# A change to a kernel

A Trainium2 kernel in Tile for eight cores. Each change is traced through the code before it is run; then its result is given, and at the end why.

## The reference

~~~python
import numpy as np
import jax
import jax.numpy as jnp
def _softmax(x, axis=-1):
    return jax.nn.softmax(x, axis=axis)
def _gelu(x):
    return jax.nn.gelu(x, approximate=True)
def _silu(x):
    return jax.nn.silu(x)
def _sigmoid(x):
    return jax.nn.sigmoid(x)
def _layernorm(x, axis=-1, eps=1e-05):
    m = jnp.mean(x, axis=axis, keepdims=True)
    v = jnp.var(x, axis=axis, keepdims=True)
    return (x - m) / jnp.sqrt(v + eps)
def _scatter_add(tgt, idx, src, axis=0):
    return tgt.at[idx].add(src)
def _segment_sum(src, seg, n):
    return jax.ops.segment_sum(src, seg, n)
kernel_name = 'mk_perceiver_d1_seqx_r2_ac9f15'
def setup_float32(seed: int=0):
    np.random.seed(seed)
    _w = jnp.asarray
    def _rec_inputs():
        import jax
        import jax.numpy as jnp
        _rk = jax.random.key(0)
        x = -7.109e-05 + 0.9999 * jax.random.normal(jax.random.fold_in(_rk, 1), (1, 256, 2048), jnp.float32)
        _lenS = 256 - jax.random.randint(jax.random.fold_in(_rk, 7), (1,), 0, max(1, 256 // 4) + 1, jnp.int32)
        _lenS2 = 25088 - jax.random.randint(jax.random.fold_in(_rk, 8), (1,), 0, max(1, 25088 // 4) + 1, jnp.int32)
        _ctx_4096P = jax.random.normal(jax.random.fold_in(_rk, 11), (1, 16, 2048), jnp.float32)
        _ctx_4096c = jax.random.dirichlet(jax.random.fold_in(_rk, 511), 0.3 * jnp.ones((16,), jnp.float32), (1, 25088))
        _ctx_4096t = jnp.einsum('bsk,bkd->bsd', _ctx_4096c, _ctx_4096P)
        _ctx_4096t = _ctx_4096t * jax.lax.rsqrt(jnp.mean(jnp.square(_ctx_4096t)) + 1e-12) * 0.953939
        ctx_4096 = -0.00010331 + 0.999899 * (_ctx_4096t + 0.3 * jax.random.normal(jax.random.fold_in(_rk, 611), (1, 25088, 2048), jnp.float32))
        return (x, ctx_4096)
    x, ctx_4096 = _rec_inputs()
    def _L0_xattn_setup():
        import jax, jax.numpy as jnp
        import numpy as np
        key = jax.random.key(0)
        k1, k2 = jax.random.split(key)
        B, Lq, Lk, D = (16, 512, 1024, 2048)
        query = jax.random.normal(k1, (B, Lq, D), dtype=jnp.float32)
        key_t = jax.random.normal(k2, (B, Lk, D), dtype=jnp.float32)
        return {'query': query, 'key': key_t}
    _L0_xattn_all = _L0_xattn_setup()
    _L0_xattn_in = {k: v for k, v in _L0_xattn_all.items() if k in ()}
    del _L0_xattn_all
    def _L0_attn_setup():
        import jax, jax.numpy as jnp
        import numpy as np
        EMB = 2048
        HEADS = 32
        SCALE = 4
        D = EMB // HEADS
        HKV = HEADS // SCALE
        B, S = (2, 1024)
        key = jax.random.key(0)
        ks = jax.random.split(key, 7)
        std = 0.02
        return {'x': jax.random.normal(ks[0], (B, S, EMB), jnp.float32), 'Wq': jax.random.normal(ks[1], (EMB, D, HEADS), jnp.float32) * std, 'bq': jnp.zeros((D, HEADS), jnp.float32), 'Wk': jax.random.normal(ks[2], (EMB, D, HKV), jnp.float32) * std, 'bk': jnp.zeros((D, HKV), jnp.float32), 'Wv': jax.random.normal(ks[3], (EMB, D, HKV), jnp.float32) * std, 'bv': jnp.zeros((D, HKV), jnp.float32)}
    _L0_attn_all = _L0_attn_setup()
    _L0_attn_in = {k: v for k, v in _L0_attn_all.items() if k in ('Wq', 'bq', 'Wk', 'bk', 'Wv', 'bv')}
    del _L0_attn_all
    def _L0_ffn_setup():
        import jax, jax.numpy as jnp
        import numpy as np
        BATCH, TOK, DIM, OUT = (4, 1024, 2048, 2048)
        E, R, TOP_K = (8, 16, 2)
        SCALING = 16.0 / R
        key = jax.random.key(0)
        ks = jax.random.split(key, 6)
        return {'x': jax.random.normal(ks[0], (BATCH, TOK, DIM), dtype=jnp.float32), 'W_base': jax.random.normal(ks[1], (OUT, DIM), dtype=jnp.float32) / np.sqrt(DIM), 'b_base': jax.random.normal(ks[2], (OUT,), dtype=jnp.float32) * 0.01, 'W_gate': jax.random.normal(ks[3], (E, DIM), dtype=jnp.float32) * 0.01, 'A': jax.random.normal(ks[4], (E, R, DIM), dtype=jnp.float32) / np.sqrt(DIM), 'B': jax.random.normal(ks[5], (OUT, OUT // OUT * R * 0 + R), dtype=jnp.float32)[None].repeat(E, 0) * 0.0 + jax.random.normal(ks[5], (E, OUT, R), dtype=jnp.float32) * 0.02}
    _L0_ffn_all = _L0_ffn_setup()
    _L0_ffn_in = {k: v for k, v in _L0_ffn_all.items() if k in ('W_base', 'b_base', 'W_gate', 'A', 'B')}
    del _L0_ffn_all
    return {'x': x, 'ctx_4096': ctx_4096, 'L0_attn_Wq': _L0_attn_in['Wq'], 'L0_attn_bq': _L0_attn_in['bq'], 'L0_attn_Wk': _L0_attn_in['Wk'], 'L0_attn_bk': _L0_attn_in['bk'], 'L0_attn_Wv': _L0_attn_in['Wv'], 'L0_attn_bv': _L0_attn_in['bv'], 'L0_ffn_W_base': _L0_ffn_in['W_base'], 'L0_ffn_b_base': _L0_ffn_in['b_base'], 'L0_ffn_W_gate': _L0_ffn_in['W_gate'], 'L0_ffn_A': _L0_ffn_in['A'], 'L0_ffn_B': _L0_ffn_in['B']}
def reference_float32(x, ctx_4096, L0_attn_Wq, L0_attn_bq, L0_attn_Wk, L0_attn_bk, L0_attn_Wv, L0_attn_bv, L0_ffn_W_base, L0_ffn_b_base, L0_ffn_W_gate, L0_ffn_A, L0_ffn_B):
    import jax
    import jax.numpy as jnp
    def _L0_xattn_ref(query, key):
        import jax, jax.numpy as jnp
        import numpy as np
        a = jnp.einsum('bqd,bkd->bqk', query, key)
        e = jax.nn.softmax(a, axis=-1)
        c = jnp.einsum('bqk,bkd->bqd', e, key)
        return c
    def _L0_attn_ref(x, Wq, bq, Wk, bk, Wv, bv):
        import jax, jax.numpy as jnp
        import numpy as np
        EMB = 2048
        HEADS = 32
        SCALE = 4
        D = EMB // HEADS
        HKV = HEADS // SCALE
        B, S = (2, 1024)
        q = jnp.einsum('bse,edh->bsdh', x, Wq) + bq
        k = jnp.einsum('bse,edh->bsdh', x, Wk) + bk
        v = jnp.einsum('bse,edh->bsdh', x, Wv) + bv
        k = jnp.repeat(k, SCALE, axis=-1)
        v = jnp.repeat(v, SCALE, axis=-1)
        scores = jnp.einsum('bsdh,bseh->bsde', q, k) / np.float32(np.sqrt(D))
        attn = jax.nn.softmax(scores, axis=-1)
        out = jnp.einsum('bsde,bseh->bsdh', attn, v)
        return out.reshape(x.shape[:-1] + (EMB,))
    def _L0_ffn_ref(x, W_base, b_base, W_gate, A, B):
        import jax, jax.numpy as jnp
        import numpy as np
        BATCH, TOK, DIM, OUT = (4, 1024, 2048, 2048)
        E, R, TOP_K = (8, 16, 2)
        SCALING = 16.0 / R
        result = jnp.einsum('bnd,od->bno', x, W_base) + b_base
        logits = jnp.einsum('bnd,ed->bne', x, W_gate)
        probs = jax.nn.softmax(logits.astype(jnp.float32), axis=-1)
        top_p, top_i = jax.lax.top_k(probs, TOP_K)
        top_p = top_p / jnp.sum(top_p, axis=-1, keepdims=True)
        top_p = top_p.astype(x.dtype)
        route_w = jnp.sum(jax.nn.one_hot(top_i, E, dtype=x.dtype) * top_p[..., None], axis=-2)
        h = jnp.einsum('bnd,erd->bner', x, A)
        hw = h * route_w[..., None]
        delta = jnp.einsum('bner,eor->bno', hw, B)
        return result + delta * SCALING
    x = x + _L0_xattn_ref(_layernorm(x, axis=-1), ctx_4096)
    x = x + _L0_attn_ref(_layernorm(x, axis=-1), L0_attn_Wq, L0_attn_bq, L0_attn_Wk, L0_attn_bk, L0_attn_Wv, L0_attn_bv)
    x = x + _L0_ffn_ref(_layernorm(x, axis=-1), L0_ffn_W_base, L0_ffn_b_base, L0_ffn_W_gate, L0_ffn_A, L0_ffn_B)
    return x
_drawn_inputs = setup_float32
def setup_float32(seed=0):
    import zlib
    import numpy as np
    out = dict(_drawn_inputs(seed))
    spreads = {'L0_attn_bq': (0.0, 0.8), 'L0_attn_bk': (0.0, 0.8), 'L0_attn_bv': (0.0, 0.8)}
    factors = {'L0_ffn_b_base': 8.0}
    for name, (base, spread) in spreads.items():
        noise = np.random.default_rng([zlib.crc32(name.encode()), seed]).standard_normal(out[name].shape)
        drawn = base * np.exp(spread * noise) if base else spread * noise
        out[name] = jnp.asarray(drawn.astype(out[name].dtype))
    for name, factor in factors.items():
        out[name] = (out[name] * factor).astype(out[name].dtype)
    return out
def setup_inputs():
    return {k: jnp.asarray(v).astype(jnp.bfloat16) for k, v in setup_float32(0).items()}
def reference(**inputs):
    out = reference_float32(**{k: v.astype(jnp.float32) for k, v in inputs.items()})
    return jax.tree.map(lambda v: v.astype(jnp.bfloat16), out)
~~~

## The kernel

This version passes the check below. Parts that the changes do not touch are left out, as marked.

~~~python
import concourse.bass as bass
import concourse.tile as tile
from concourse import mybir
bf = mybir.dt.bfloat16
f32 = mybir.dt.float32
u32 = mybir.dt.uint32
AF = mybir.ActivationFunctionType
ALU = mybir.AluOpType
AX = mybir.AxisListType
G8 = [list(range(8))]
ALL = ("core_a", "core_b", "hbm")
def input_shard_spec():
    return {
        "ctx_4096": (None, ALL, None),
        "L0_attn_Wq": (ALL, None, None),
        "L0_ffn_W_base": (ALL, None),
        "L0_ffn_b_base": (ALL,),
        "L0_ffn_B": (None, ALL, None),
    }
CT = 4096
T0 = 25 * CT
T1 = T0 + 9 * CT
QT = T1 + 8 * CT
P0O = QT + 32768
CONST = P0O + 4352
WC = 392
def kernel(tc, ins, outs):
# ... lines 28 to 35 left out
    wqs_loc = nc.dram_tensor("wqs_loc", [128, 1024], bf)
    wqs_all = nc.dram_tensor("wqs_all", [1024, 1024], bf)
    with tc.sbuf_pool(name="big", bufs=1) as sp, tc.psum_pool(name="ps", bufs=1) as pp, tc.manual_schedule(engines={mybir.EngineType.Activation, mybir.EngineType.Pool, mybir.EngineType.SP, mybir.EngineType.DVE, mybir.EngineType.PE}):
        cnt = [0]
        def st(shape, dt, off):
            cnt[0] += 1
            return sp.tile(shape, dt, name=f"s{cnt[0]}", offset=off)
        def pt(shape, dt, bank):
            cnt[0] += 1
            return pp.tile(shape, dt, name=f"p{cnt[0]}", offset=bank * 2048)
        coff = [CONST]
        def const(shape, dt):
            n = 1
            for s in shape[1:]:
                n *= s
            nb = n * mybir.dt.size(dt)
            o = coff[0]
            coff[0] += (nb + 31) // 32 * 32
            return st(shape, dt, o)
        ident = const([128, 128], bf)
# ... lines 56 to 76 left out
        def load_ctx(t):
            ct[t] = st([128, 2048], bf, t * CT)
            if t < 24:
                nc.sync.dma_start(out=ct[t][:], in_=ctx[0, t * 128:(t + 1) * 128, :])
            else:
                nc.sync.dma_start(out=ct[t][0:64, :], in_=ctx[0, 3072:3136, :])
        xo = st([32, 2048], bf, 17 * CT)
        sel = const([128, 16], bf)
# ... lines 85 to 90 left out
        nc.sync.dma_start(out=xo[:], in_=x[0, bass.ds(pid * 32, 32), :])
        nc.sync.dma_start(out=sel[:], in_=ident[:, bass.ds(pid * 16, 16)])
        for t in range(8, 17):
            load_ctx(t)
        def own_x_T(bank):
            ps = pt([128, 16, 32], bf, bank)
            for t in range(16):
                nc.tensor.transpose(ps[:, t, :], xo[:].rearrange("p (m t) -> p t m", t=16)[:, t], ident[0:32, 0:32])
            nc.scalar.copy(xmT[:], ps[:])
        def rsqrt(y, v, hv, a):
            i32 = mybir.dt.int32
            n = y.shape[1]
            nc.vector.tensor_scalar(out=y.bitcast(i32), in0=v.bitcast(i32), scalar1=-0.5, scalar2=float(0x5F3759DF), op0=ALU.mult, op1=ALU.add)
            nc.vector.tensor_scalar(out=hv, in0=v, scalar1=-0.5, scalar2=None, op0=ALU.mult)
            for _ in range(3):
                for c in range(n):
                    k = slice(c, c + 1)
                    nc.vector.scalar_tensor_tensor(out=a[:, k], in0=y[:, k], scalar=hv[:, k], in1=y[:, k], op0=ALU.mult, op1=ALU.mult)
                nc.vector.scalar_tensor_tensor(out=y, in0=a, scalar=1.5, in1=y, op0=ALU.add, op1=ALU.mult)
        qT = st([128, 2, 64, 128], bf, QT)
        def x_center(h):
            scr = st([128, 2048], bf, (22 + h) * CT)
            a, b = (1024, 2048)
            s = xst[:, h]
            nc.vector.reduce_sum(out=s[:, 0:1], in_=xt[h][:, 0:a], axis=AX.X)
            nc.scalar.activation(out=scr[:, a:b], in_=xt[h][:, a:b], func=AF.Copy, accum_out=s[:, 1:2])
            nc.vector.tensor_tensor(out=s[:, 2:3], in0=s[:, 0:1], in1=s[:, 1:2], op=ALU.add)
            nc.vector.tensor_scalar(out=s[:, 2:3], in0=s[:, 2:3], scalar1=1.0 / 2048, scalar2=None, op0=ALU.mult)
            nc.vector.tensor_scalar(out=xt[h][:], in0=xt[h][:], scalar1=s[:, 2:3], scalar2=None, op0=ALU.subtract)
            xT = st([128, 1024], f32, (20 + h) * CT)
            nc.vector.transpose(xT[:], xt[h][:].bitcast(f32))
            return xT, scr
        def x_var(h, scr):
            s = xst[:, h]
            nc.scalar.activation(out=scr[:], in_=xt[h][:], func=AF.Square, accum_out=s[:, 3:4])
        def x_rstd(h):
            s = xst[:, h]
            nc.vector.tensor_scalar(out=s[:, 4:5], in0=s[:, 3:4], scalar1=1.0 / 2048, scalar2=1e-5, op0=ALU.mult, op1=ALU.add)
            rsqrt(s[:, 6:7], s[:, 4:5], s[:, 0:1], s[:, 1:2])
            nc.vector.tensor_scalar(out=s[:, 7:8], in0=s[:, 6:7], scalar1=-1.0, scalar2=None, op0=ALU.mult)
        def q_round(h, c, xT, bank, n_dve):
            ps = pt([128, 4, 512], f32, bank)
            xb = xT[:].bitcast(bf)
# ... lines 134 to 145 left out
        T = [None] * 3
        P = [None] * 3
        poff = [P0O, T0 + 8 * CT, T1]
        def do_T(b, k):
            if T[b] is None:
                T[b] = st([128, len(blocks[b]), 2048], bf, toff[b])
            t = blocks[b][k]
            n = 64 if t == 24 else 128
            nc.vector.transpose(T[b][0:n, k, :].bitcast(f32), ct[t][0:n, :].bitcast(f32))
# ... lines 155 to 191 left out
        def tail_sum(h):
            nc.vector.tensor_tensor(out=la[:, h, 0:1], in0=la[:, h, 0:1], in1=sm[:, h, 15:16], op=ALU.add)
# ... lines 194 to 212 left out
        def prep_wq():
            wq = st([128, 2, 2048], bf, T1 + CT)
            qt = [st([128, 512], f32, T1 + 3 * CT + i * 2048) for i in range(2)]
            ws = st([128, 1024], bf, T1 + 7 * CT + 2048)
            for c in range(2):
                nc.sync.dma_start(out=wq[:, c], in_=Wq.rearrange("(p a) d h -> a p (d h)", a=2)[c])
            for c in range(2):
                v = wq[:, c].rearrange("p (x r) -> p x r", r=4)
                for k in range(2):
                    nc.gpsimd.tensor_tensor(out=qt[k][:], in0=v[:, :, 2 * k], in1=v[:, :, 2 * k + 1], op=ALU.add)
                nc.gpsimd.tensor_tensor(out=ws[:, c * 512:(c + 1) * 512], in0=qt[0][:], in1=qt[1][:], op=ALU.add)
            return ws
# ... lines 225 to 270 left out
        PT = st([128, 25, 256], bf, T1 + CT)
        dgs = st([128, 2, 2, 128], bf, T1 + CT + 12800)
        def alphas(h):
            nc.scalar.activation(out=al[:, h, 0:2], in_=mr[:, h, 0:2], func=AF.Exp, bias=sm[:, h, 3:4], scale=xst[:, h, 6:7])
            for b in range(2):
                nc.vector.tensor_scalar(out=dgs[:, h, b], in0=ident[:], scalar1=al[:, h, b:b + 1], scalar2=None, op0=ALU.mult)
            nc.vector.tensor_tensor(out=sm[:, h, 8:10], in0=la[:, h, 0:2], in1=al[:, h, 0:2], op=ALU.mult)
            nc.vector.tensor_tensor(out=sm[:, h, 8:9], in0=sm[:, h, 8:9], in1=sm[:, h, 9:10], op=ALU.add)
            nc.vector.tensor_tensor(out=mlx[:, h, 1:2], in0=sm[:, h, 8:9], in1=la[:, h, 2:3], op=ALU.add)
            nc.vector.tensor_scalar(out=mlx[:, h, 0:1], in0=sm[:, h, 3:4], scalar1=-1.0, scalar2=None, op0=ALU.mult)
# ... lines 281 to 296 left out
        with tc.collective(replica_groups=G8, shared_outs=[wqs_all[:]], sems=1) as cc:
            inc = cc.remote_dma_broadcast_einops(wqs_all[:].rearrange("a b -> (a b)"), wqs_loc[:].rearrange("a b -> (a b)"),
                                                 remote_sem=cc.sems[0], repeat="R c -> S (R c)")
            cc.wait_inc(cc.sems[0], inc, acquire=[wqs_all[:]])
        qk(2, 1, 24, 43)
        for k in range(7):
# ... lines 303 to 307 left out
        with tc.collective(replica_groups=G8, shared_outs=[mla[:]], sems=1) as cc:
            inc = cc.remote_dma_broadcast_einops(mla[:], mlx[:].rearrange("p h k -> p (h k)"), remote_sem=cc.sems[0],
                                                 repeat="R p f -> S p R f")
            cc.wait_inc(cc.sems[0], inc, acquire=[mla[:]])
        ct_t = [ct[blocks[b][k]] for (b, k) in order]
        acc = {}
        def pv(t, lo, hi, n0=0, n1=25):
            if t not in acc:
                acc[t] = pt([128, 256], f32, t % 4)
            for n in range(n0, n1):
                m = 64 if n == 24 else 128
                nc.tensor.matmul(acc[t][:, lo:hi], lhsT=ct_t[n][0:m].rearrange("k (m t) -> k t m", t=16)[:, t],
                                 rhs=PT[0:m, n, lo:hi], start=(n == 0), stop=(n == 24))
# ... lines 321 to 328 left out
        mo = [P0O + 512]
        def misc(shape, dt):
            n = mybir.dt.size(dt)
            for v in shape[1:]:
                n *= v
            o = mo[0]
            mo[0] += (n + 31) // 32 * 32
            assert mo[0] <= CONST
            return st(shape, dt, o)
# ... lines 338 to 342 left out
        maskf = misc([128, 32], f32)
# ... lines 344 to 346 left out
        ones1 = misc([1, 128], bf)
# ... lines 348 to 356 left out
        nc.vector.reciprocal(out=gs[:, :, 19], in_=gs[:, :, 18])
# ... lines 358 to 365 left out
        W = st([128, 3, 16, 512], bf, T1 + CT + 12800)
        bo = [T0]
        def phb(shape, dt, at=None):
            n = mybir.dt.size(dt)
            for v in shape[1:]:
                n *= v
            o = bo[0] if at is None else at
            if at is None:
                bo[0] += (n + 31) // 32 * 32
                assert bo[0] <= T1 + CT
            return st(shape, dt, o)
        recvs = [phb([128, 3, 8, 32], bf) for _ in range(5)] + [phb([128, 1, 8, 32], bf)]
        xs = phb([128, 2, 32], f32)
        def recv(t):
            return recvs[t // 3][:, t % 3]
        x1all = phb([128, 16, 8, 32], bf)
        G = phb([128, 256], f32)
        x12 = phb([128, 16, 2, 32], f32)
        x1b = phb([128, 16, 32], bf)
        SG = bo[0]
# ... lines 386 to 407 left out
        def wsums(t):
            if t not in (4, 7, 10, 13):
                return
            c = (t - 4) // 3
            src = wbn[:, c] if c < 3 else gn[:]
            o = fs[c] = phb([128 if c < 3 else 8, 5, 128], bf, T0 + 1536 * c)
            with nc.allow_low_precision(reason="sums of 4 and 16 bf16 weights, accumulated in fp32"):
                nc.vector.tensor_reduce(out=o[:, 0:4], in_=src.rearrange("p (m g r) -> p g m r", g=4, r=4), axis=AX.X, op=ALU.add)
                nc.vector.tensor_reduce(out=o[:, 4], in_=o[:, 0:4].rearrange("p g m -> p m g"), axis=AX.X, op=ALU.add)
        stp = pt([128, 2, 32], f32, 5)
        def evac(t):
            nc.vector.tensor_tensor(out=send[t % 3][:].rearrange("p s t -> p (s t)"), in0=acc[t][:], in1=G[:], op=ALU.mult)
        def combine(t):
            a = x12[:, t, 0]
            nc.vector.tensor_reduce(out=a, in_=recv(t).rearrange("p r t -> p t r"), axis=AX.X, op=ALU.add)
            nc.vector.tensor_tensor(out=a, in0=a, in1=xmT[:, t], op=ALU.add)
            if t == 15:
                nc.vector.tensor_tensor(out=x12[:, t, 1], in0=a, in1=a, op=ALU.mult)
            nc.scalar.copy(x1b[:, t], a)
            if t < 15:
                nc.scalar.activation(out=x12[:, t, 1], in_=a, func=AF.Square)
        def accum(t):
            if t == 1:
                nc.vector.tensor_tensor(out=xs[:], in0=x12[:, 0], in1=x12[:, 1], op=ALU.add)
            elif t > 1:
                nc.vector.tensor_tensor(out=xs[:], in0=xs[:], in1=x12[:, t], op=ALU.add)
        def stats(src, first):
            nc.tensor.matmul(stp[:].rearrange("p a t -> p (a t)"), lhsT=ones[:], rhs=src.rearrange("p a t -> p (a t)"),
                             start=first, stop=not first)
        pj = pt([128, 3, 2, 64], f32, 6)
        cs = pt([128, 3, 2, 64], f32, 7)
        def proj(dst, src, t):
            for cg in range(4):
                nc.tensor.matmul(dst[32 * cg:32 * cg + 32], lhsT=src,
                                 rhs=W[:, :, t].rearrange("p s (d g) -> p s g d", g=8)[:, :, 2 * cg:2 * cg + 2],
                                 start=(t == 0), stop=(t == 15), tile_position=(0, 32 * cg))
        def bc_x1(cc, t, sem):
            return cc.remote_dma_broadcast_einops(x1all[:, t], x1b[:, t], remote_sem=sem, repeat="R p t -> S p R t")
        with tc.collective(replica_groups=G8, shared_outs=[r[:] for r in recvs] + [x1all[:]], sems=18) as cc:
            agi = 0
            for t in range(16):
# ... lines 449 to 451 left out
                inc = cc.remote_dma_broadcast_einops(recv(t), send[t % 3][:], remote_sem=cc.sems[t],
                                                     rearrange="R p S f -> S p R f")
                cc.wait_inc(cc.sems[t], inc, acquire=[recv(t)])
                if t >= 1:
                    combine(t - 1)
# ... lines 457 to 462 left out
            combine(15)
            cc.wait_inc(cc.sems[16], agi, acquire=[x1all[:, 0:15]])
            inc = bc_x1(cc, 15, cc.sems[17])
            cc.wait_inc(cc.sems[17], inc, acquire=[x1all[:, 15:16]])
        for t in range(13):
            proj(cs, onesb[:], t)
# ... lines 469 to 474 left out
        fo = [0]
        def tmp(shape, dt):
            n = mybir.dt.size(dt)
            for v in shape[1:]:
                n *= v
            o = fo[0]
            fo[0] += (n + 31) // 32 * 32
            assert fo[0] <= T0
            return st(shape, dt, o)
        bbr = tmp([1, 256], bf)
        nc.sync.dma_start(out=bbr[:], in_=bb.rearrange("(o f) -> o f", o=1))
        wt = tmp([128, 16, WC], bf)
        wsum = tmp([128, 6, WC], bf)
        bt = tmp([128, 256], bf)
        def ffn_T(k):
            ps = pt([128, 2, WC], bf, (4, 5, 7)[k % 3])
            n = 2 if k < 10 else 1
            for i in range(n):
                t = 2 * k + i
                for c in range(3):
                    src = wbn[:, c].rearrange("p (m t) -> p t m", t=16)[:, t] if k < 8 else fs[c][:, t - 16]
                    nc.tensor.transpose(ps[:, i, c * 128:(c + 1) * 128], src, ident[:])
                src = gn[:].rearrange("p (m t) -> p t m", t=16)[:, t] if k < 8 else fs[3][:, t - 16]
                nc.tensor.transpose(ps[:, i, 384:392], src, ident[0:8, 0:8])
            o = wt[:, 2 * k:2 * k + n] if k < 8 else wsum[:, 2 * k - 16:2 * k - 16 + n]
            nc.scalar.copy(o, ps[:, 0:n])
        st1 = tmp([128, 2, 32], f32)
        s1 = tmp([128, 8], f32)
# ... lines 503 to 513 left out
        QK = tmp([128, 2, 2, 64], bf)
        Vd = tmp([128, 2, 2, 64], bf)
        def fix(a, b):
            nc.vector.scalar_tensor_tensor(out=yf[:, a:b], in0=csb[:, a:b], scalar=s1[:, 2:3], in1=pj[:, a:b], op0=ALU.mult, op1=ALU.add)
            nc.vector.scalar_tensor_tensor(out=QK[:] if a == 0 else Vd[:, :, 0], in0=yf[:, a:b] if a == 0 else yf[:, 2],
                                           scalar=s1[:, 5:6], in1=biasB[:, a:b] if a == 0 else biasB[:, 2],
                                           op0=ALU.mult, op1=ALU.add)
        Qm = tmp([128, 2, 32, 64], bf)
        def qmask(t0, t1, eng):
            if eng is nc.scalar:
                for t in range(t0, t1):
                    eng.activation(out=Qm[:, :, t], in_=QK[:, 0], func=AF.Copy, scale=maskf[:, t:t + 1])
            else:
                n = t1 - t0
                eng.tensor_tensor(out=Qm[:, :, t0:t1], in0=QK[:, 0].unsqueeze(2).to_broadcast([128, 2, n, 64]),
                                  in1=mask[:, t0:t1].unsqueeze(1).unsqueeze(3).to_broadcast([128, 2, n, 64]), op=ALU.mult)
        fix(0, 2)
        qmask(0, 8, nc.vector)
        qmask(8, 15, nc.scalar)
        qmask(15, 23, nc.gpsimd)
        qmask(23, 32, nc.vector)
        fix(2, 3)
        nc.vector.tensor_scalar(out=st2[:], in0=stp[:], scalar1=16.0, scalar2=None, op0=ALU.mult)
        for k in range(6):
            ffn_T(k)
        VT1 = tmp([128, 9, 32], bf)
        nc.gpsimd.memset(VT1[:, 8], 1.0)
        nc.scalar.copy(Vd[:, :, 1], Vd[:, :, 0])
        S = [pt([128, 8, 64], f32, 2), pt([128, 8, 64], f32, 3)]
        smx = tmp([128, 16], f32)
        Sx = tmp([128, 16, 64], f32)
        Pa = tmp([128, 16, 64], bf)
        PTm = tmp([128, 8, 256], bf)
        def scores(c):
            for pr in range(8):
                for g in range(2):
                    p = 8 * c + pr
                    nc.tensor.matmul(S[c][:, pr], lhsT=Qm[:, g, 2 * p:2 * p + 2].rearrange("p t d -> p (t d)"), rhs=QK[:, 1, g],
                                     start=(g == 0), stop=(g == 1))
        def smax(c):
            r = slice(8 * c, 8 * c + 8)
            nc.vector.tensor_reduce(out=smx[:, r], in_=S[c][:], axis=AX.X, op=ALU.max)
            nc.vector.tensor_tensor(out=Sx[:, r], in0=S[c][:], in1=smx[:, r].unsqueeze(2).to_broadcast([128, 8, 64]), op=ALU.subtract)
            nc.scalar.activation(out=Pa[:, r], in_=Sx[:, r], func=AF.Exp, scale=0.125)
        def p_trans(k):
            ps = pt([128, 2, 256], f32, k)
            for i in range(2):
                q = 2 * k + i
                nc.tensor.matmul(ps[:, i].rearrange("p (m u) -> p m u", u=2), lhsT=Pa[:, 2 * q:2 * q + 2].rearrange("p a e -> p (a e)"),
                                 rhs=ident[:].unsqueeze(2).to_broadcast([128, 128, 2]), start=True, stop=True)
            if k % 2:
                nc.vector.tensor_copy(PTm[:, 2 * k:2 * k + 2], ps[:])
            else:
                nc.scalar.copy(PTm[:, 2 * k:2 * k + 2], ps[:])
        fa = pt([128, 2, 256], f32, 4)
        fh = pt([128, 2, 136], f32, 7)
        def ffn_a(lhs, rhs, first):
            for h in range(2):
                nc.tensor.matmul(fa[:, h], lhsT=lhs[:, 4 * h:4 * h + 4].rearrange("p r t -> p (r t)"), rhs=rhs[:, 0:256],
                                 start=first and h == 0, stop=False)
        def ffn_h(lhs, rhs, first, last):
            for h in range(2):
                nc.tensor.matmul(fh[:, h], lhsT=lhs[:, 4 * h:4 * h + 4].rearrange("p r t -> p (r t)"), rhs=rhs[:, 256:392],
                                 start=first and h == 0, stop=last and h == 1)
        def ffn_x(t0, t1):
            for t in range(t0, t1):
                ffn_a(x1all[:, t], wt[:, t], t == 0)
                ffn_h(x1all[:, t], wt[:, t], t == 0, False)
        scores(0)
        scores(1)
        vps = pt([128, 2, 128], bf, 6)
        for g in range(2):
            nc.tensor.transpose(vps[:, g], Vd[:, g].rearrange("p u e -> p (u e)"), ident[:])
        smax(0)
        for k in (6, 7):
            ffn_T(k)
        smax(1)
        for k in (8, 9, 10):
            ffn_T(k)
        p_trans(0)
        p_trans(1)
        nc.vector.tensor_copy(VT1[:, 0:8].rearrange("p (c g) t -> p g c t", g=2), vps[:].rearrange("p g (c t) -> p g c t", t=32))
        bps = pt([128, 256], bf, 6)
        for c in range(2):
            nc.tensor.transpose(bps[:, c * 128:(c + 1) * 128], bn[:, c].rearrange("p e r -> p (e r)"), ident[:])
        ffn_x(0, 2)
        p_trans(2)
        p_trans(3)
        nc.scalar.copy(bt[:], bps[:])
        ffn_x(2, 4)
        O = [pt([128, 16, 9], f32, 0), pt([128, 16, 9], f32, 1)]
        for q in range(8):
            for t2 in range(2):
                for hf in range(2):
                    nc.tensor.matmul(O[hf][:, 2 * q + t2], lhsT=PTm[64 * hf:64 * hf + 64, q, t2 * 128:t2 * 128 + 128],
                                     rhs=VT1[64 * hf:64 * hf + 64, :, 4 * q + 2 * hf + t2], start=True, stop=True)
        rec = tmp([128, 2, 16], f32)
        Oa = tmp([128, 2, 16, 4], f32)
        us = tmp([128, 4, 2, 32], f32)
        Ob = tmp([128, 4, 32], f32)
        pay = tmp([128, 4, 32], bf)
        pst = tmp([128, 2, 32], f32)
        Oall = tmp([128, 4, 8, 32], bf)
        sall = tmp([128, 2, 8, 32], f32)
        nm = tmp([128, 8, 32], bf)
        xr = tmp([128, 4, 32], f32)
        nc.gpsimd.tensor_tensor(out=xr[:], in0=x12[:, 0:16:4, 0], in1=x12[:, 1:16:4, 0], op=ALU.add)
        for k in (2, 3):
            nc.gpsimd.tensor_tensor(out=xr[:], in0=xr[:], in1=x12[:, k:16:4, 0], op=ALU.add)
        nc.gpsimd.tensor_scalar(out=xr[:], in0=xr[:], scalar1=2.0, scalar2=None, op0=ALU.mult)
        for hf in range(2):
            nc.vector.reciprocal(out=rec[:, hf], in_=O[hf][:, :, 8])
        for hf in range(2):
            nc.vector.tensor_scalar(out=Oa[:, hf], in0=O[hf][:, :, 0:4], scalar1=hm[:, 0:1], scalar2=None, op0=ALU.mult)
        for hf in range(2):
            nc.vector.scalar_tensor_tensor(out=Oa[:, hf], in0=O[hf][:, :, 4:8], scalar=hm[:, 1:2], in1=Oa[:, hf], op0=ALU.mult, op1=ALU.add)
        for hf in range(2):
            nc.vector.tensor_tensor(out=Ob[:].rearrange("p g (q f u) -> p f g q u", q=8, f=2)[:, hf],
                                    in0=Oa[:, hf].rearrange("p (q u) g -> p g q u", u=2),
                                    in1=rec[:, hf].rearrange("p (q u) -> p q u", u=2).unsqueeze(1).to_broadcast([128, 4, 8, 2]), op=ALU.mult)
        nc.vector.tensor_copy(pay[:], Ob[:])
        nc.vector.scalar_tensor_tensor(out=us[:, :, 1], in0=Ob[:], scalar=4.0, in1=xr[:], op0=ALU.mult, op1=ALU.add)
        nc.scalar.mul(us[:, :, 0], Ob[:], 4.0)
        nc.vector.tensor_tensor(out=us[:, :, 1], in0=us[:, :, 1], in1=Ob[:], op=ALU.mult)
        sp2 = pt([128, 2, 32], f32, 5)
        nc.tensor.matmul(sp2[:].rearrange("p a t -> p (a t)"), lhsT=ones[:], rhs=st2[:].rearrange("p a t -> p (a t)"), start=True, stop=False)
        ffn_x(4, 9)
        for k in range(4):
            nc.tensor.matmul(sp2[:].rearrange("p a t -> p (a t)"), lhsT=ones[:], rhs=us[:, k].rearrange("p a t -> p (a t)"),
                             start=False, stop=(k == 3))
        m2 = tmp([128, 32], f32)
        nc.vector.tensor_scalar(out=pst[:, 0], in0=sp2[:, 0], scalar1=-1.0, scalar2=None, op0=ALU.mult)
        nc.vector.tensor_tensor(out=m2[:], in0=pst[:, 0], in1=pst[:, 0], op=ALU.mult)
        nc.vector.scalar_tensor_tensor(out=pst[:, 1], in0=sp2[:, 1], scalar=1e-5, in1=m2[:], op0=ALU.add, op1=ALU.subtract)
        with tc.collective(replica_groups=G8, shared_outs=[Oall[:], sall[:]], sems=2) as cc:
            inc = cc.remote_dma_broadcast_einops(Oall[:], pay[:], remote_sem=cc.sems[0], repeat="R p g t -> S p g R t")
            cc.wait_inc(cc.sems[0], inc, acquire=[Oall[:]])
            inc = cc.remote_dma_broadcast_einops(sall[:], pst[:], remote_sem=cc.sems[1], repeat="R p g t -> S p g R t")
            cc.wait_inc(cc.sems[1], inc, acquire=[sall[:]])
        ffn_x(9, 16)
        rp = pt([128, 2, 256], f32, 6)
        for h in range(2):
            nc.tensor.matmul(rp[:, h], lhsT=ones1[:], rhs=bbr[:], start=(h == 0), stop=False)
            for t in range(16):
                nc.tensor.matmul(rp[:, h].rearrange("p (m t) -> p t m", t=16)[:, t],
                                 lhsT=x1all[:, t, 4 * h:4 * h + 4].rearrange("p r t -> p (r t)"), rhs=sel[:], start=False, stop=False)
        for g in range(4):
            ffn_h(Oall[:, g], wsum[:, g], False, False)
        for g in range(4):
            ffn_a(Oall[:, g], wsum[:, g], False)
        nc.vector.tensor_copy(nm[:], sall[:, 0])
        rsp = pt([128, 2], f32, 2)
        for h in range(2):
            nc.tensor.matmul(rsp[:, h:h + 1], lhsT=sall[0:1, 1, 4 * h:4 * h + 4].rearrange("p r t -> p (r t)"), rhs=maskf[0:1, 0:1],
                             start=True, stop=True)
        ffn_h(nm[:], wsum[:, 4], False, True)
        ffn_a(nm[:], wsum[:, 4], False)
        for h in range(2):
            for g in range(4):
                nc.tensor.matmul(rp[:, h].rearrange("p (m g r) -> p g m r", g=4, r=4)[:, g],
                                 lhsT=Oall[:, g, 4 * h:4 * h + 4].rearrange("p r t -> p (r t)"),
                                 rhs=sel[:].unsqueeze(2).to_broadcast([128, 16, 4]), start=False, stop=(g == 3 and h == 1))
        rsw = tmp([128, 4, 2], f32)
        rs2 = rsw[:, 3]
        rsd = tmp([128, 2, 256], f32)
        io = tmp([128, 8], f32)
        for e in range(8):
            nc.gpsimd.memset(io[:, e:e + 1], float(e))
        nc.vector.tensor_copy(rsw[:, 0], rsp[:])
        rsqrt(rs2, rsw[:, 0], rsw[:, 1], rsw[:, 2])
        ga = tmp([128, 2, 16], f32)
        gi = tmp([128, 2, 8], u32)
        gx = tmp([128, 2, 2], f32)
        gr = tmp([128, 2, 2, 8], f32)
        gd = tmp([128, 8, 2], f32)
        nc.vector.tensor_copy(ga[:, :, 0:8], fh[:, :, 128:136])
        for h in range(2):
            nc.vector.max(out=ga[:, h, 8:16], in_=ga[:, h, 0:8])
        nc.vector.tensor_tensor(out=gd[:, 0], in0=ga[:, :, 9], in1=ga[:, :, 8], op=ALU.subtract)
        for h in range(2):
            nc.scalar.activation(out=gd[:, 2, h:h + 1], in_=gd[:, 0, h:h + 1], func=AF.Exp, scale=rs2[:, h:h + 1])
        for h in range(2):
            nc.vector.max_index(out=gi[:, h], in_max=ga[:, h, 8:16], in_values=ga[:, h, 0:8])
        nc.vector.tensor_copy(gx[:], gi[:, :, 0:2])
        nc.scalar.copy(rsd[:], rp[:])
        for h in range(2):
            nc.vector.tensor_scalar(out=gr[:, h, 0], in0=io[:], scalar1=gx[:, h, 0:1], scalar2=None, op0=ALU.is_equal)
            nc.vector.tensor_scalar(out=gr[:, h, 1], in0=io[:], scalar1=gx[:, h, 1:2], scalar2=gd[:, 2, h:h + 1], op0=ALU.is_equal, op1=ALU.mult)
        nc.vector.tensor_scalar(out=gd[:, 3], in0=gd[:, 2], scalar1=1.0, scalar2=None, op0=ALU.add)
        nc.vector.tensor_tensor(out=gr[:, :, 0], in0=gr[:, :, 0], in1=gr[:, :, 1], op=ALU.add)
        nc.vector.reciprocal(out=gd[:, 4], in_=gd[:, 3])
        hw = tmp([128, 2, 8, 16], bf)
        hwT = tmp([128, 2, 128], bf)
        hwp = pt([128, 2, 128], bf, 3)
        fin = [tmp([128, 256], bf) for _ in range(2)]
        og = [tmp([128, 8, 256], bf) for _ in range(2)]
        for h in range(2):
            nc.vector.scalar_tensor_tensor(out=hw[:, h], in0=fh[:, h, 0:128].rearrange("p (e r) -> p e r", r=16), scalar=gd[:, 4, h:h + 1],
                                           in1=gr[:, h, 0].unsqueeze(2).to_broadcast([128, 8, 16]), op0=ALU.mult, op1=ALU.mult)
        for h in range(2):
            nc.tensor.transpose(hwp[:, h], hw[:, h].rearrange("p e r -> p (e r)"), ident[:])
        nc.scalar.copy(hwT[:, 0], hwp[:, 0])
        nc.vector.tensor_copy(hwT[:, 1], hwp[:, 1])
        for h in range(2):
            nc.tensor.matmul(fa[:, h], lhsT=hwT[:, h], rhs=bt[:], start=False, stop=(h == 1))
        with tc.collective(replica_groups=G8, shared_outs=[og[0][:], og[1][:]], sems=2) as cc:
            for h in range(2):
                nc.vector.scalar_tensor_tensor(out=fin[h][:], in0=fa[:, h], scalar=rs2[:, h:h + 1], in1=rsd[:, h], op0=ALU.mult, op1=ALU.add)
                inc = cc.remote_dma_broadcast_einops(og[h][:], fin[h][:], remote_sem=cc.sems[h], repeat="R p f -> S p R f")
                cc.wait_inc(cc.sems[h], inc, acquire=[og[h][:]])
        for h in range(2):
            nc.sync.dma_start(out=out[0, 128 * h:128 * h + 128, :], in_=og[h][:].rearrange("p r f -> p (r f)"))
~~~

## The check

Each version is built for the chip and then run in the instruction-level simulator with its race detector on. The run must end, and the outputs must be finite and agree with the reference within bounds. A version can fail by a data race, a semaphore race, a deadlock, NaN or inf, wrong values, a read of memory that it has not written, or a refusal by the build. The simulator fills memory that was never written with NaN and refuses most reads of bytes that still belong to an earlier tile. Tile gives a tile its slot at its first write; tiles of one tag take their slots in the order in which the code first writes them, while other ready work may be reordered; a deadlock over slots is found when the kernel is built.

## Change 1, to the kernel above

~~~diff
--- before.py
+++ after.py
@@ -97,16 +97,18 @@
             for t in range(16):
                 nc.tensor.transpose(ps[:, t, :], xo[:].rearrange("p (m t) -> p t m", t=16)[:, t], ident[0:32, 0:32])
             nc.scalar.copy(xmT[:], ps[:])
-        def rsqrt(y, v, hv, a):
+        def rsqrt(y, v, a, u):
             i32 = mybir.dt.int32
-            n = y.shape[1]
+            cols = [slice(c, c + 1) for c in range(y.shape[1])]
             nc.vector.tensor_scalar(out=y.bitcast(i32), in0=v.bitcast(i32), scalar1=-0.5, scalar2=float(0x5F3759DF), op0=ALU.mult, op1=ALU.add)
-            nc.vector.tensor_scalar(out=hv, in0=v, scalar1=-0.5, scalar2=None, op0=ALU.mult)
-            for _ in range(3):
-                for c in range(n):
-                    k = slice(c, c + 1)
-                    nc.vector.scalar_tensor_tensor(out=a[:, k], in0=y[:, k], scalar=hv[:, k], in1=y[:, k], op0=ALU.mult, op1=ALU.mult)
-                nc.vector.scalar_tensor_tensor(out=y, in0=a, scalar=1.5, in1=y, op0=ALU.add, op1=ALU.mult)
+            for k in cols:
+                nc.vector.scalar_tensor_tensor(out=a[:, k], in0=y[:, k], scalar=v[:, k], in1=y[:, k], op0=ALU.mult, op1=ALU.mult)
+            nc.vector.scalar_tensor_tensor(out=y, in0=a, scalar=-3.0, in1=y, op0=ALU.add, op1=ALU.mult)
+            for k in cols:
+                nc.vector.scalar_tensor_tensor(out=a[:, k], in0=y[:, k], scalar=v[:, k], in1=y[:, k], op0=ALU.mult, op1=ALU.mult)
+            nc.vector.tensor_scalar(out=y, in0=y, scalar1=-0.01171875, scalar2=None, op0=ALU.mult)
+            nc.vector.scalar_tensor_tensor(out=u, in0=a, scalar=-40.0 / 3, in1=a, op0=ALU.add, op1=ALU.mult)
+            nc.vector.scalar_tensor_tensor(out=y, in0=u, scalar=80.0, in1=y, op0=ALU.add, op1=ALU.mult)
         qT = st([128, 2, 64, 128], bf, QT)
         def x_center(h):
             scr = st([128, 2048], bf, (22 + h) * CT)
@@ -486,8 +488,8 @@
         wt = tmp([128, 16, WC], bf)
         wsum = tmp([128, 6, WC], bf)
         bt = tmp([128, 256], bf)
-        def ffn_T(k):
-            ps = pt([128, 2, WC], bf, (4, 5, 7)[k % 3])
+        def ffn_T(k, bank):
+            ps = pt([128, 2, WC], bf, bank)
             n = 2 if k < 10 else 1
             for i in range(n):
                 t = 2 * k + i
@@ -529,16 +531,12 @@
                                   in1=mask[:, t0:t1].unsqueeze(1).unsqueeze(3).to_broadcast([128, 2, n, 64]), op=ALU.mult)
         fix(0, 2)
         qmask(0, 8, nc.vector)
-        qmask(8, 15, nc.scalar)
-        qmask(15, 23, nc.gpsimd)
-        qmask(23, 32, nc.vector)
+        qmask(21, 32, nc.gpsimd)
+        qmask(8, 21, nc.vector)
         fix(2, 3)
         nc.vector.tensor_scalar(out=st2[:], in0=stp[:], scalar1=16.0, scalar2=None, op0=ALU.mult)
-        for k in range(6):
-            ffn_T(k)
         VT1 = tmp([128, 9, 32], bf)
         nc.gpsimd.memset(VT1[:, 8], 1.0)
-        nc.scalar.copy(Vd[:, :, 1], Vd[:, :, 0])
         S = [pt([128, 8, 64], f32, 2), pt([128, 8, 64], f32, 3)]
         smx = tmp([128, 16], f32)
         Sx = tmp([128, 16, 64], f32)
@@ -561,58 +559,59 @@
                 q = 2 * k + i
                 nc.tensor.matmul(ps[:, i].rearrange("p (m u) -> p m u", u=2), lhsT=Pa[:, 2 * q:2 * q + 2].rearrange("p a e -> p (a e)"),
                                  rhs=ident[:].unsqueeze(2).to_broadcast([128, 128, 2]), start=True, stop=True)
-            if k % 2:
+            if k < 3:
                 nc.vector.tensor_copy(PTm[:, 2 * k:2 * k + 2], ps[:])
             else:
                 nc.scalar.copy(PTm[:, 2 * k:2 * k + 2], ps[:])
         fa = pt([128, 2, 256], f32, 4)
-        fh = pt([128, 2, 136], f32, 7)
-        def ffn_a(lhs, rhs, first):
+        hp = pt([32, 136], f32, 7)
+        def ffn_a(lhs, rhs, first, last=False):
             for h in range(2):
                 nc.tensor.matmul(fa[:, h], lhsT=lhs[:, 4 * h:4 * h + 4].rearrange("p r t -> p (r t)"), rhs=rhs[:, 0:256],
-                                 start=first and h == 0, stop=False)
+                                 start=first and h == 0, stop=last and h == 1)
         def ffn_h(lhs, rhs, first, last):
-            for h in range(2):
-                nc.tensor.matmul(fh[:, h], lhsT=lhs[:, 4 * h:4 * h + 4].rearrange("p r t -> p (r t)"), rhs=rhs[:, 256:392],
-                                 start=first and h == 0, stop=last and h == 1)
+            nc.tensor.matmul(hp[:], lhsT=lhs, rhs=rhs[:, 256:392], start=first, stop=last)
         def ffn_x(t0, t1):
             for t in range(t0, t1):
                 ffn_a(x1all[:, t], wt[:, t], t == 0)
-                ffn_h(x1all[:, t], wt[:, t], t == 0, False)
+                ffn_h(x1b[:, t], wt[:, t], t == 0, False)
+        for k in range(5):
+            ffn_T(k, (4, 5, 7)[k % 3])
         scores(0)
         scores(1)
         vps = pt([128, 2, 128], bf, 6)
         for g in range(2):
             nc.tensor.transpose(vps[:, g], Vd[:, g].rearrange("p u e -> p (u e)"), ident[:])
         smax(0)
-        for k in (6, 7):
-            ffn_T(k)
+        for k in (5, 6):
+            ffn_T(k, (4, 5, 7)[k % 3])
         smax(1)
-        for k in (8, 9, 10):
-            ffn_T(k)
         p_trans(0)
         p_trans(1)
         nc.vector.tensor_copy(VT1[:, 0:8].rearrange("p (c g) t -> p g c t", g=2), vps[:].rearrange("p g (c t) -> p g c t", t=32))
+        ffn_T(7, 5)
         bps = pt([128, 256], bf, 6)
         for c in range(2):
             nc.tensor.transpose(bps[:, c * 128:(c + 1) * 128], bn[:, c].rearrange("p e r -> p (e r)"), ident[:])
-        ffn_x(0, 2)
         p_trans(2)
         p_trans(3)
         nc.scalar.copy(bt[:], bps[:])
-        ffn_x(2, 4)
+        ffn_x(0, 4)
         O = [pt([128, 16, 9], f32, 0), pt([128, 16, 9], f32, 1)]
         for q in range(8):
             for t2 in range(2):
                 for hf in range(2):
                     nc.tensor.matmul(O[hf][:, 2 * q + t2], lhsT=PTm[64 * hf:64 * hf + 64, q, t2 * 128:t2 * 128 + 128],
                                      rhs=VT1[64 * hf:64 * hf + 64, :, 4 * q + 2 * hf + t2], start=True, stop=True)
+        for k in (8, 9, 10):
+            ffn_T(k, 2 + k % 2)
         rec = tmp([128, 2, 16], f32)
         Oa = tmp([128, 2, 16, 4], f32)
         us = tmp([128, 4, 2, 32], f32)
         Ob = tmp([128, 4, 32], f32)
         pay = tmp([128, 4, 32], bf)
         pst = tmp([128, 2, 32], f32)
+        nmo = tmp([128, 32], bf)
         Oall = tmp([128, 4, 8, 32], bf)
         sall = tmp([128, 2, 8, 32], f32)
         nm = tmp([128, 8, 32], bf)
@@ -621,6 +620,9 @@
         for k in (2, 3):
             nc.gpsimd.tensor_tensor(out=xr[:], in0=xr[:], in1=x12[:, k:16:4, 0], op=ALU.add)
         nc.gpsimd.tensor_scalar(out=xr[:], in0=xr[:], scalar1=2.0, scalar2=None, op0=ALU.mult)
+        io = tmp([32, 8], f32)
+        for e in range(8):
+            nc.gpsimd.memset(io[:, e:e + 1], float(e))
         for hf in range(2):
             nc.vector.reciprocal(out=rec[:, hf], in_=O[hf][:, :, 8])
         for hf in range(2):
@@ -637,88 +639,88 @@
         nc.vector.tensor_tensor(out=us[:, :, 1], in0=us[:, :, 1], in1=Ob[:], op=ALU.mult)
         sp2 = pt([128, 2, 32], f32, 5)
         nc.tensor.matmul(sp2[:].rearrange("p a t -> p (a t)"), lhsT=ones[:], rhs=st2[:].rearrange("p a t -> p (a t)"), start=True, stop=False)
-        ffn_x(4, 9)
+        ffn_x(4, 12)
         for k in range(4):
             nc.tensor.matmul(sp2[:].rearrange("p a t -> p (a t)"), lhsT=ones[:], rhs=us[:, k].rearrange("p a t -> p (a t)"),
                              start=False, stop=(k == 3))
+        ffn_x(12, 16)
+        for g in range(4):
+            ffn_h(pay[:, g], wsum[:, g], False, False)
         m2 = tmp([128, 32], f32)
+        sc = tmp([32, 32], f32)
+        s3 = tmp([32, 8], f32)
         nc.vector.tensor_scalar(out=pst[:, 0], in0=sp2[:, 0], scalar1=-1.0, scalar2=None, op0=ALU.mult)
+        nc.vector.tensor_copy(nmo[:], pst[:, 0])
         nc.vector.tensor_tensor(out=m2[:], in0=pst[:, 0], in1=pst[:, 0], op=ALU.mult)
         nc.vector.scalar_tensor_tensor(out=pst[:, 1], in0=sp2[:, 1], scalar=1e-5, in1=m2[:], op0=ALU.add, op1=ALU.subtract)
-        with tc.collective(replica_groups=G8, shared_outs=[Oall[:], sall[:]], sems=2) as cc:
+        ffn_h(nmo[:], wsum[:, 4], False, True)
+        nc.vector.scalar_tensor_tensor(out=sc[:], in0=pst[0:32, 1], scalar=1.0, in1=maskf[0:32], op0=ALU.mult, op1=ALU.mult, accum_out=s3[:, 0:1])
+        rsqrt(s3[:, 1:2], s3[:, 0:1], s3[:, 2:3], s3[:, 3:4])
+        hwa = tmp([128, 8, 32], bf)
+        hwT = tmp([128, 32], bf)
+        ga = tmp([32, 16], f32)
+        gi = tmp([32, 8], u32)
+        gx = tmp([32, 2], f32)
+        gr = tmp([32, 2, 8], f32)
+        gd = tmp([32, 8], f32)
+        hw = tmp([32, 8, 16], bf)
+        with tc.collective(replica_groups=G8, shared_outs=[Oall[:], sall[:], hwa[:]], sems=3) as cc:
             inc = cc.remote_dma_broadcast_einops(Oall[:], pay[:], remote_sem=cc.sems[0], repeat="R p g t -> S p g R t")
             cc.wait_inc(cc.sems[0], inc, acquire=[Oall[:]])
             inc = cc.remote_dma_broadcast_einops(sall[:], pst[:], remote_sem=cc.sems[1], repeat="R p g t -> S p g R t")
             cc.wait_inc(cc.sems[1], inc, acquire=[sall[:]])
-        ffn_x(9, 16)
-        rp = pt([128, 2, 256], f32, 6)
-        for h in range(2):
-            nc.tensor.matmul(rp[:, h], lhsT=ones1[:], rhs=bbr[:], start=(h == 0), stop=False)
-            for t in range(16):
-                nc.tensor.matmul(rp[:, h].rearrange("p (m t) -> p t m", t=16)[:, t],
-                                 lhsT=x1all[:, t, 4 * h:4 * h + 4].rearrange("p r t -> p (r t)"), rhs=sel[:], start=False, stop=False)
-        for g in range(4):
-            ffn_h(Oall[:, g], wsum[:, g], False, False)
-        for g in range(4):
-            ffn_a(Oall[:, g], wsum[:, g], False)
+            nc.vector.tensor_copy(ga[:, 0:8], hp[:, 128:136])
+            nc.vector.max(out=ga[:, 8:16], in_=ga[:, 0:8])
+            nc.vector.tensor_tensor(out=gd[:, 0:1], in0=ga[:, 9:10], in1=ga[:, 8:9], op=ALU.subtract)
+            nc.scalar.activation(out=gd[:, 1:2], in_=gd[:, 0:1], func=AF.Exp, scale=s3[:, 1:2])
+            nc.vector.max_index(out=gi[:], in_max=ga[:, 8:16], in_values=ga[:, 0:8])
+            nc.vector.tensor_copy(gx[:], gi[:, 0:2])
+            nc.vector.tensor_scalar(out=gr[:, 0], in0=io[:], scalar1=gx[:, 0:1], scalar2=None, op0=ALU.is_equal)
+            nc.vector.tensor_scalar(out=gr[:, 1], in0=io[:], scalar1=gx[:, 1:2], scalar2=gd[:, 1:2], op0=ALU.is_equal, op1=ALU.mult)
+            nc.vector.tensor_scalar(out=gd[:, 2:3], in0=gd[:, 1:2], scalar1=1.0, scalar2=None, op0=ALU.add)
+            nc.vector.tensor_tensor(out=gr[:, 0], in0=gr[:, 0], in1=gr[:, 1], op=ALU.add)
+            nc.vector.reciprocal(out=gd[:, 3:4], in_=gd[:, 2:3])
+            nc.vector.tensor_scalar(out=gr[:, 0], in0=gr[:, 0], scalar1=s3[:, 1:2], scalar2=None, op0=ALU.mult)
+            nc.vector.scalar_tensor_tensor(out=hw[:], in0=hp[:, 0:128].rearrange("p (e r) -> p e r", r=16), scalar=gd[:, 3:4],
+                                           in1=gr[:, 0].unsqueeze(2).to_broadcast([32, 8, 16]), op0=ALU.mult, op1=ALU.mult)
+            rp = pt([128, 2, 256], f32, 6)
+            for h in range(2):
+                nc.tensor.matmul(rp[:, h], lhsT=ones1[:], rhs=bbr[:], start=(h == 0), stop=False)
+                for t in range(16):
+                    nc.tensor.matmul(rp[:, h].rearrange("p (m t) -> p t m", t=16)[:, t],
+                                     lhsT=x1all[:, t, 4 * h:4 * h + 4].rearrange("p r t -> p (r t)"), rhs=sel[:], start=False, stop=False)
+            for g in range(4):
+                ffn_a(Oall[:, g], wsum[:, g], False)
+            for h in range(2):
+                for g in range(4):
+                    nc.tensor.matmul(rp[:, h].rearrange("p (m g r) -> p g m r", g=4, r=4)[:, g],
+                                     lhsT=Oall[:, g, 4 * h:4 * h + 4].rearrange("p r t -> p (r t)"),
+                                     rhs=sel[:].unsqueeze(2).to_broadcast([128, 16, 4]), start=False, stop=False)
+            hwp = pt([128, 32], bf, 3)
+            nc.tensor.transpose(hwp[:], hw[:].rearrange("p e r -> p (e r)"), ident[0:32, 0:32])
+            nc.vector.tensor_copy(hwT[:], hwp[:])
+            inc = cc.remote_dma_broadcast_einops(hwa[:], hwT[:], remote_sem=cc.sems[2], repeat="R p t -> S p R t")
+            cc.wait_inc(cc.sems[2], inc, acquire=[hwa[:]])
         nc.vector.tensor_copy(nm[:], sall[:, 0])
         rsp = pt([128, 2], f32, 2)
         for h in range(2):
             nc.tensor.matmul(rsp[:, h:h + 1], lhsT=sall[0:1, 1, 4 * h:4 * h + 4].rearrange("p r t -> p (r t)"), rhs=maskf[0:1, 0:1],
                              start=True, stop=True)
-        ffn_h(nm[:], wsum[:, 4], False, True)
-        ffn_a(nm[:], wsum[:, 4], False)
-        for h in range(2):
-            for g in range(4):
-                nc.tensor.matmul(rp[:, h].rearrange("p (m g r) -> p g m r", g=4, r=4)[:, g],
-                                 lhsT=Oall[:, g, 4 * h:4 * h + 4].rearrange("p r t -> p (r t)"),
-                                 rhs=sel[:].unsqueeze(2).to_broadcast([128, 16, 4]), start=False, stop=(g == 3 and h == 1))
+        ffn_a(nm[:], wsum[:, 4], False, True)
         rsw = tmp([128, 4, 2], f32)
         rs2 = rsw[:, 3]
-        rsd = tmp([128, 2, 256], f32)
-        io = tmp([128, 8], f32)
-        for e in range(8):
-            nc.gpsimd.memset(io[:, e:e + 1], float(e))
+        fs_ = tmp([128, 2, 256], f32)
         nc.vector.tensor_copy(rsw[:, 0], rsp[:])
         rsqrt(rs2, rsw[:, 0], rsw[:, 1], rsw[:, 2])
-        ga = tmp([128, 2, 16], f32)
-        gi = tmp([128, 2, 8], u32)
-        gx = tmp([128, 2, 2], f32)
-        gr = tmp([128, 2, 2, 8], f32)
-        gd = tmp([128, 8, 2], f32)
-        nc.vector.tensor_copy(ga[:, :, 0:8], fh[:, :, 128:136])
         for h in range(2):
-            nc.vector.max(out=ga[:, h, 8:16], in_=ga[:, h, 0:8])
-        nc.vector.tensor_tensor(out=gd[:, 0], in0=ga[:, :, 9], in1=ga[:, :, 8], op=ALU.subtract)
+            nc.scalar.activation(out=fs_[:, h], in_=fa[:, h], func=AF.Copy, scale=rs2[:, h:h + 1])
         for h in range(2):
-            nc.scalar.activation(out=gd[:, 2, h:h + 1], in_=gd[:, 0, h:h + 1], func=AF.Exp, scale=rs2[:, h:h + 1])
-        for h in range(2):
-            nc.vector.max_index(out=gi[:, h], in_max=ga[:, h, 8:16], in_values=ga[:, h, 0:8])
-        nc.vector.tensor_copy(gx[:], gi[:, :, 0:2])
-        nc.scalar.copy(rsd[:], rp[:])
-        for h in range(2):
-            nc.vector.tensor_scalar(out=gr[:, h, 0], in0=io[:], scalar1=gx[:, h, 0:1], scalar2=None, op0=ALU.is_equal)
-            nc.vector.tensor_scalar(out=gr[:, h, 1], in0=io[:], scalar1=gx[:, h, 1:2], scalar2=gd[:, 2, h:h + 1], op0=ALU.is_equal, op1=ALU.mult)
-        nc.vector.tensor_scalar(out=gd[:, 3], in0=gd[:, 2], scalar1=1.0, scalar2=None, op0=ALU.add)
-        nc.vector.tensor_tensor(out=gr[:, :, 0], in0=gr[:, :, 0], in1=gr[:, :, 1], op=ALU.add)
-        nc.vector.reciprocal(out=gd[:, 4], in_=gd[:, 3])
-        hw = tmp([128, 2, 8, 16], bf)
-        hwT = tmp([128, 2, 128], bf)
-        hwp = pt([128, 2, 128], bf, 3)
+            nc.tensor.matmul(rp[:, h], lhsT=hwa[:, 4 * h:4 * h + 4].rearrange("p r t -> p (r t)"), rhs=bt[:], start=False, stop=(h == 1))
         fin = [tmp([128, 256], bf) for _ in range(2)]
         og = [tmp([128, 8, 256], bf) for _ in range(2)]
-        for h in range(2):
-            nc.vector.scalar_tensor_tensor(out=hw[:, h], in0=fh[:, h, 0:128].rearrange("p (e r) -> p e r", r=16), scalar=gd[:, 4, h:h + 1],
-                                           in1=gr[:, h, 0].unsqueeze(2).to_broadcast([128, 8, 16]), op0=ALU.mult, op1=ALU.mult)
-        for h in range(2):
-            nc.tensor.transpose(hwp[:, h], hw[:, h].rearrange("p e r -> p (e r)"), ident[:])
-        nc.scalar.copy(hwT[:, 0], hwp[:, 0])
-        nc.vector.tensor_copy(hwT[:, 1], hwp[:, 1])
-        for h in range(2):
-            nc.tensor.matmul(fa[:, h], lhsT=hwT[:, h], rhs=bt[:], start=False, stop=(h == 1))
         with tc.collective(replica_groups=G8, shared_outs=[og[0][:], og[1][:]], sems=2) as cc:
             for h in range(2):
-                nc.vector.scalar_tensor_tensor(out=fin[h][:], in0=fa[:, h], scalar=rs2[:, h:h + 1], in1=rsd[:, h], op0=ALU.mult, op1=ALU.add)
+                nc.vector.tensor_tensor(out=fin[h][:], in0=rp[:, h], in1=fs_[:, h], op=ALU.add)
                 inc = cc.remote_dma_broadcast_einops(og[h][:], fin[h][:], remote_sem=cc.sems[h], repeat="R p f -> S p R f")
                 cc.wait_inc(cc.sems[h], inc, acquire=[og[h][:]])
         for h in range(2):
~~~

### Trace

1. Hunks in order.
 - `rsqrt`: signature `(y, v, a, u)`, with one Newton step followed by one higher-order step.
 - `ffn_T`: takes its bank as an argument.
 - qmask block: three calls become two, the scalar-engine share goes, the `ffn_T` 0..5 loop moves, and `nc.scalar.copy(Vd[:, :, 1], Vd[:, :, 0])` is deleted.
 - `p_trans`: the evacuation split becomes `k < 3`.
 - `fh` [128,2,136] becomes `hp` [32,136] in bank 7; `ffn_h` uses own-token operands.
 - `ffn_T`/`p_trans`/`ffn_x` are reordered; `ffn_T(7, 5)`, and 8..10 go to banks 2, 3, 2.
 - `nmo` is new; `io` shrinks to 32 partitions and moves.
 - Tail: `sc`, `s3` and `hwa` are new; gating moves to the 32 own tokens inside a collective with 3 semaphores; `rp` takes the final LoRA product; `fs_` replaces `rsd`.

2. `rsqrt` arithmetic. With seed y and v: `a = v*y*y`, then `y = (a - 3)*y`, which is -2 times the Newton value n. Next `a = 4b` with b = v·n². `y` times -0.01171875 is n·3/128. `u = (4b - 40/3)*4b`, and `(u + 80)*y` is n(0.375b² - 1.25b + 1.875), the right third-order form. At b = 1 it gives n. The old call `rsqrt(s[:, 6:7], s[:, 4:5], s[:, 0:1], s[:, 1:2])` still matches: columns 0 and 1 are scratch, both written before they are read. Values are sound.

3. qmask coverage. `qmask(0, 8, nc.vector)`, `qmask(21, 32, nc.gpsimd)` and `qmask(8, 21, nc.vector)` cover tokens 0..31 exactly once. GpSimd reads `QK` and `mask`, writes `Qm`, all SBUF, so the Trainium skill's ban on GpSimd in PSUM is not touched.

4. The deleted copy: who now writes `Vd[:, :, 1]`? `Vd = tmp([128, 2, 2, 64], bf)` has axes p, g, u, e. `fix(2, 3)` has a = 2, so its output is `Vd[:, :, 0]`, shape [128, 2, 64], which is u = 0 only. The deleted line was `nc.scalar.copy(Vd[:, :, 1], Vd[:, :, 0])`, filling u = 1. From `Vd = tmp(...)` to the end every line is printed, and the lines left out just above come before the name exists. No other line writes `Vd`. So elements 64..127 of each g row, 128 bytes per g and partition, are unwritten under that name.

5. Is that half read? `nc.tensor.transpose(vps[:, g], Vd[:, g].rearrange("p u e -> p (u e)"), ident[:])` reads all 128 columns for g = 0 and g = 1: columns 0..63 are u = 0, columns 64..127 are u = 1. This is an unconditional read on TensorE. What do those bytes hold? `tmp` counts from 0 with `assert fo[0] <= T0`, that is, over the `ct` tiles' range [0, 25*CT). The first four entries alone take 512 + 12544 + 4704 + 512 = 18272 bytes, so `Vd` lies beyond that inside the old context range, where `load_ctx` had placed tiles at `t * CT`. The u = 1 bytes thus still belong to an earlier tile, or have never been written.

6. Does the value matter as well? Transposed, u = 1 lands on partitions 64..127 of `vps`, is copied to `VT1[:, 0:8]`, and the O matmuls use `VT1[64 * hf:64 * hf + 64, ...]`; with hf = 1 they take exactly partitions 64..127. So that half is live data for odd pairs, not padding. The access at the transpose is the first failure, ahead of any value.

7. Could a build refusal come first? New operands are checked.
 - `hp` [32,136] f32 is 544 bytes, within one 2 KiB bank. `ffn_h(x1b[:, t], ...)` has lhsT [128,32] and rhs [128,136].
 - `fs_[:, h]` is a ScalarE read of `fa` from PSUM into SBUF with a per-partition scale.
 - `accum_out=s3[:, 0:1]` belongs to a `scalar_tensor_tensor` on `pst[0:32, 1]` and `maskf[0:32]`, both [32,32], both starting in quadrant 0.
 - `fin[h]` adds `rp[:, h]` (PSUM) and `fs_[:, h]` (SBUF): one PSUM tensor input, as the PSUM page allows.
 - `hw` reads `hp` from PSUM and `gr` from SBUF, again one PSUM tensor input.
 - The space change is small: `hwa` adds 512 bytes while `hwT`, `hw`, `gr` and others shrink.
 No refusal follows from a line.

8. PSUM banks. `ffn_T` k = 0..4 uses 4, 5, 7, 4, 5; `stp` in bank 5 was read into `st2` before. k = 5, 6 use 7, 4; k = 7 uses 5. `ffn_x(0, 4)` then opens `fa` (4) and `hp` (7) after those. `p_trans(2)` and `p_trans(3)` hold banks 2 and 3, then k = 8, 9, 10 use 2, 3, 2, each evacuated by `nc.scalar.copy(o, ps[:, 0:n])`. `sp2` takes 5 after k = 7, `rp` takes 6 after `bps`, `hwp` takes 3, `rsp` takes 2. Is any accumulation cut by a start flag? `fa`, `hp`, `sp2` and `rp` each own a bank while open, so the zero region clears nothing foreign.

9. Is `wt` or `wsum` read too early? `ffn_x(0, 4)` needs t = 0..3, from k = 0 and 1. `ffn_x(4, 12)` and `(12, 16)` reach t = 15, from k = 7, issued earlier. `wsum` 0..4 come from k = 8, 9, 10, before `ffn_h(pay[:, g], wsum[:, g], ...)`. All written first.

10. The gating tail. `maskf` is used by the old scalar qmask as a per-partition token selector; its writer is left out, so the diagonal reading stays unconfirmed. The `s3`, `ga`, `gi`, `gx`, `gr` and `gd` columns are each written before use: `gd` 0, 1, 2, 3 in order. `hwa` is received under `cc.sems[2]` with `acquire=[hwa[:]]`, and the `rp` product reads it after. The output is fa·rs2 plus rp, and `gr` carries the own `s3[:, 1:2]` factor, so scales agree.

11. Weighing. Step 4 is certain on every schedule: the second half of each `Vd` row has no writer and the `vps` transposes read it unconditionally. Nothing found in steps 7 to 10 stops the build or a prior instruction. The forecast is that the run stops at the transpose of `Vd[:, g]`, refused as a read of unwritten or foreign bytes; NaN or wrong values would be only its later consequence.

Verdict before the run: it reads memory that it has not written, or goes out of bounds (chance of passing: 3 in 100).

### Result

The version gave wrong values.

~~~text
AssertionError: relative error 1.140803e-01 > 2e-2
assert 0.11408025437388636 < 0.02
~~~

## Trying a fix

Steps 4 and 6 found this fault. The relative error 1.140803e-01, above 2e-2, fits finite stale bytes in `Vd[:, :, 1]` feeding `VT1[64:128]` and `O[1]`. The deleted copy must be supplied between `fix(2, 3)` and the `vps` transposes; no other printed line has the slip.

~~~diff
--- before.py
+++ after.py
@@ -538,4 +538,5 @@
         VT1 = tmp([128, 9, 32], bf)
         nc.gpsimd.memset(VT1[:, 8], 1.0)
+        nc.scalar.copy(Vd[:, :, 1], Vd[:, :, 0])
         S = [pt([128, 8, 64], f32, 2), pt([128, 8, 64], f32, 3)]
         smx = tmp([128, 16], f32)
~~~

Both `u` halves of `Vd` now hold V before `nc.tensor.transpose(vps[:, g], ...)`, so both halves of `VT1` are valid. The copy follows `fix(2, 3)` in program order, adds no tile, and takes no PSUM bank. The remaining risk is a second numeric fault in the gating tail, such as the meaning of `accum_out` or of `maskf`; the moderate size of the error makes a broken variance there unlikely. Chance of passing: 90 in 100.

The patched version passed the check.

The pass confirms that the missing copy was the whole fault the check saw; it does not show what the stale bytes held, and the patched version was not run on a chip. The patch cures the fault. It gives up one deletion, since ScalarE does the copy again. A VectorE copy right after `fix(2, 3)` is another place to mend.

## Why change 1 failed

The rule that decides the case comes from the code: each half of a tile that a matmul reads needs to have been written before the read, by one instruction for both halves or by one for each. Before the change `nc.scalar.copy(Vd[:, :, 1], Vd[:, :, 0])` was the writer of the u = 1 half. Column 8 of `VT1` is still 1.0, so `rec` stays right while the numerators for 16 of each core's 32 tokens are wrong. On the chip the failing version's output would depend on stale bytes too.

The trace in hindsight. Step 4 and step 6 up to its last sentence hold and decide the case. The slip is in the last sentence of step 6, which puts the first failure at the transpose, and in the forecast of step 11: both take this read for one that is refused, while the check says only that the simulator refuses most reads of bytes that still belong to an earlier tile. The check states that a tile gets its slot at its first write. `fix(2, 3)` makes that write into `Vd[:, :, 0]` alone, before the transposes; their read of `Vd[:, :, 1]` was still not refused, as the failing run bears out.

The other branch, that the bytes have never been written, most likely does not hold. `load_ctx` places tiles at `t * CT`, and `tmp` asserts `fo[0] <= T0`, so the range had most likely been filled with finite data, not left as NaN. Only the loads of tiles 8 to 16 are printed, and the exact offset of `Vd` depends on lines left out. Step 11 ranked wrong values as "only its later consequence", while they were what the check reported.

To carry over. When a change deletes a copy that filled part of a tile, find another writer for that part before each read; if the reused memory once held finite data and the read is not among those that the simulator refuses, as the transpose here was not, expect stale finite values rather than a refusal or NaN.
